# A change to a kernel

A Trainium2 kernel in Tile for eight cores. Each change is traced through the code before it is run; then its result is given, and at the end why.

## The inputs

From the reference program:

~~~python
kernel_name = 'mk_seq_preln_d1_jaxref_r8_d3fe8d'
~~~

The reference program's inputs, by name, type and shape, before any split over the cores:

~~~text
L0_attn_x: bfloat16 [2, 2048, 128]
L0_attn_Wq: bfloat16 [128, 128]
L0_attn_bq: bfloat16 [128]
L0_attn_Wk: bfloat16 [128, 128]
L0_attn_bk: bfloat16 [128]
L0_attn_Wv: bfloat16 [128, 1024]
L0_attn_bv: bfloat16 [1024]
L0_attn_gamma: bfloat16 [128]
L0_attn_beta: bfloat16 [128]
L0_ffn_Wg: bfloat16 [128, 8]
L0_ffn_bg: bfloat16 [8]
L0_ffn_W0: bfloat16 [8, 128, 512]
L0_ffn_b0: bfloat16 [8, 512]
L0_ffn_W1: bfloat16 [8, 128, 512]
L0_ffn_b1: bfloat16 [8, 512]
L0_ffn_W2: bfloat16 [8, 512, 128]
L0_ffn_b2: bfloat16 [8, 128]
~~~

## The kernel

This version passes the check below. Lines that stand in the diff are not repeated here, as marked.

~~~python
import concourse.bass as bass
import concourse.tile as tile
from concourse import mybir
from concourse.masks import make_identity
F32 = mybir.dt.float32
BF16 = mybir.dt.bfloat16
F16 = mybir.dt.float16
U32 = mybir.dt.uint32
AF = mybir.ActivationFunctionType
OP = mybir.AluOpType
AX = mybir.AxisListType
EPS = 1e-5
SHIFT = 7.0
def input_shard_spec():
    hp = ("core_b", "hbm")
    return {
        "L0_attn_x": ("core_a", None, None),
        "L0_attn_Wq": (None, hp),
        "L0_attn_bq": (hp,),
        "L0_attn_Wk": (None, hp),
        "L0_attn_bk": (hp,),
        "L0_attn_Wv": (None, hp),
        "L0_attn_bv": (hp,),
    }
def kernel(tc, ins, outs):
    nc = tc.nc
    x = ins["L0_attn_x"]
    out = outs[0]
    pe, dve, act, pool, sp = nc.tensor, nc.vector, nc.scalar, nc.gpsimd, nc.sync
    import contextlib
    with contextlib.ExitStack() as st:
        cst = st.enter_context(tc.sbuf_pool(name="cst", bufs=1))
        wrk = st.enter_context(tc.sbuf_pool(name="wrk", bufs=2))
        ppool = st.enter_context(tc.sbuf_pool(name="pp", bufs=3))
        psS = st.enter_context(tc.psum_pool(name="psS", bufs=2))
# ... lines 36 to 59 stand in the diff
        w1b = cst.tile([128, 8, 512], BF16, name="w1b")
        w0b = cst.tile([128, 8, 512], BF16, name="w0b")
        W0, W1, W2 = ins["L0_ffn_W0"], ins["L0_ffn_W1"], ins["L0_ffn_W2"]
        wg = cst.tile([128, 8], BF16, name="wg")
        wgb = cst.tile([128, 8], BF16, name="wgb")
        b2 = cst.tile([8, 128], BF16, name="b2")
        sp.dma_start(out=w1s[0:127], in_=W1[:, 0:127, :].rearrange("e d h -> d e h"))
        sp.dma_start(out=w1b[0:127], in_=W1[:, 127:128, :].rearrange("e o h -> o e h").broadcast_to([127, 8, 512]))
        sp.dma_start(out=w0s[0:127], in_=W0[:, 0:127, :].rearrange("e d h -> d e h"))
# ... lines 69 to 167 stand in the diff
            for n in ns:
                dve.bn_stats(stt_[:, n, :], xt[:, n, :])
            for n in ns:
                dve.bn_aggr(mv[:, n, :], stt_[:, n, :])
# ... lines 172 to 247 stand in the diff
            dve.reciprocal(rec[:], pv[:, :, 16])
# ... lines 249 to 255 stand in the diff
            dve.bn_aggr(m2[:], bs[:])
            ve = wrk.tile([128, 1], F32, name="ve")
# ... lines 258 to 274 stand in the diff
            lgs = wrk.tile([128, 8], F32, name="lgs")
            dve.tensor_copy(lgs[:], lg[:])
# ... lines 277 to 312 stand in the diff
                g = psP.tile([128, 512], F32, name="g", tag="g")[:]
                h = psP.tile([128, 512], F32, name="h", tag="h")[:]
# ... lines 315 to 322 stand in the diff
                    hc = wrk.tile([128, 512], BF16, name="hc")
                    act.copy(hc[:], h)
                    dve.tensor_tensor(uu[:], sl[:], hc[:], OP.mult)
                else:
                    dve.tensor_tensor(uu[:], sl[:], h, OP.mult)
            else:
                t = wrk.tile([128, 512], F32, name="t")
                act.activation(t[:], g, AF.Tanh, scale=0.5)
                s = wrk.tile([128, 512], F32, name="s")
                dve.scalar_tensor_tensor(s[:], t[:], 1.0, g, OP.add, OP.mult)
                dve.tensor_tensor(uu[:], s[:], h, OP.mult)
            d[("u", e)] = uu
        def ffn_down(un, e):
            d = ST[un]
            uu = d.pop(("u", e))
            y = psP.tile([128, 128], F32, name="yt", tag="y")
            for j in range(4):
                pe.matmul(y[:], uu[:, j * 128 : j * 128 + 128], w2s[:, e, j, :], start=(j == 0), stop=(j == 3))
            acc = d["x1"]
            if e == 7:
                acc = cst.tile([128, 128], BF16, name=f"res{un}")
                d["res"] = acc
            dve.scalar_tensor_tensor(acc[:], y[:], d["cc"][:, e : e + 1], d["x1"][:], OP.mult, OP.add)
        outr = out[:, :, :].rearrange("b s d -> (b s) d").rearrange("(r h p u) d -> h u p r d", r=8, h=2, u=2)
        def send(un):
            hl, u = un // 2, un % 2
            res = ST[un]["res"]
            ev = cst.tile([128, 8, 128], BF16, name=f"ev{un}")
            with tc.collective(replica_groups=[list(range(8))], shared_outs=[ev[:]], sems=1) as cc:
                (recv,) = cc.sems
# ... lines 353 to 418 stand in the diff
~~~

## The check

Each version is built for the chip and then run in the instruction-level simulator with its race detector on. The run must end, and the outputs must be finite and agree with the reference within bounds. A version can fail by a data race, a semaphore race, a deadlock, NaN or inf, wrong values, a read of memory that it has not written, or a refusal by the build. The simulator fills memory that was never written with NaN and refuses most reads of bytes that still belong to an earlier tile. Tile gives a tile its slot at its first write; tiles of one tag take their slots in the order in which the code first writes them, while other ready work may be reordered; a deadlock over slots is found when the kernel is built. The race detector takes semaphore waits and drains, with what follows from them, as order. Queue order serves between TensorE's matmuls and transposes, except in the row-tile case below; on another engine it does not order a compute instruction's write after an earlier compute instruction's read, whatever the distance. It also counts as data races, when nothing orders them, two engines on one PSUM bank and 32-partition quadrant, reads included; two matmuls from different row tiles of one tiling mode into one bank and quadrant; and two Pool instructions in which different Q7 cores both read or both write the same 16 partitions, the cores being counted from each operand's start partition. A wait on an engine's compute instruction covers its earlier compute instructions. Most reads of SBUF or PSUM bytes last written under another tensor's name are refused, padding included.

## Change 1, to the kernel above

~~~diff
--- before.py
+++ after.py
@@ -36,24 +36,29 @@
         psP = st.enter_context(tc.psum_pool(name="psP", bufs=1))
         xt = cst.tile([128, 16, 128], BF16, name="xt")
         xsrc = x[0].rearrange("(p n) d -> p n d", n=16)
-        wqkv = cst.tile([128, 2, 32], BF16, name="wqkv")
+        wr = cst.tile([128, 3, 32], BF16, name="wr")
         wv = cst.tile([128, 256], BF16, name="wv")
         gb = cst.tile([128, 2], BF16, name="gb")
-        brow = cst.tile([1, 32 + 256], BF16, name="brow")
+        bqp = cst.tile([1, 2, 32], BF16, name="bqp")
+        bvr = cst.tile([1, 256], BF16, name="bvr")
         xr = cst.tile([128, 2, 2, 128], BF16, name="xr")
+        dve.memset(wr[:], 0.0)
+        dve.memset(bqp[:], 0.0)
         sp.dma_start(out=xt[:, 0:4, :], in_=xsrc[:, 0:4, :])
-        act.dma_start(out=wqkv[:, 0, :], in_=ins["L0_attn_Wk"][:, :])
-        pool.dma_start(out=gb[:, 0:1], in_=ins["L0_attn_gamma"][:].rearrange("(p o) -> p o", o=1))
-        sp.dma_start(out=wqkv[:, 1, :], in_=ins["L0_attn_Wq"][:, :])
-        pool.dma_start(out=gb[:, 1:2], in_=ins["L0_attn_beta"][:].rearrange("(p o) -> p o", o=1))
-        sp.dma_start(out=brow[:, 0:32], in_=ins["L0_attn_bq"][:].rearrange("(o c) -> o c", o=1))
+        act.dma_start(out=wr[:, 0, :], in_=ins["L0_attn_Wk"][:, :])
+        with nc.allow_non_contiguous_dma("padded heads"):
+            for h in range(2):
+                act.dma_start(out=wr[:, 1 + h, h * 16 : h * 16 + 16], in_=ins["L0_attn_Wq"][:, h * 16 : h * 16 + 16])
+        sp.dma_start(out=gb[:, 0:1], in_=ins["L0_attn_gamma"][:].rearrange("(p o) -> p o", o=1))
         sp.dma_start(out=xt[:, 4:8, :], in_=xsrc[:, 4:8, :])
-        sp.dma_start(out=brow[:, 32:288], in_=ins["L0_attn_bv"][:].rearrange("(o c) -> o c", o=1))
+        sp.dma_start(out=gb[:, 1:2], in_=ins["L0_attn_beta"][:].rearrange("(p o) -> p o", o=1))
+        for h in range(2):
+            sp.dma_start(out=bqp[:, h, h * 16 : h * 16 + 16], in_=ins["L0_attn_bq"][h * 16 : h * 16 + 16].rearrange("(o c) -> o c", o=1))
         sp.dma_start(out=wv[:], in_=ins["L0_attn_Wv"][:, :])
         sp.dma_start(out=xt[:, 8:16, :], in_=xsrc[:, 8:16, :])
+        sp.dma_start(out=bvr[:], in_=ins["L0_attn_bv"][:].rearrange("(o c) -> o c", o=1))
         pid = sp.partition_id()
         xrows = x[0][bass.ds((pid % 4) * 512, 512), :]
-        sp.dma_start(out=xr[:], in_=xrows.rearrange("(h p u) d -> p h u d", h=2, u=2))
         w1s = cst.tile([128, 8, 512], BF16, name="w1s")
         w0s = cst.tile([128, 8, 512], BF16, name="w0s")
         w2s = cst.tile([128, 8, 4, 128], BF16, name="w2s")
@@ -69,99 +74,100 @@
         sp.dma_start(out=w0b[0:127], in_=W0[:, 127:128, :].rearrange("e o h -> o e h").broadcast_to([127, 8, 512]))
         sp.dma_start(out=w1s[127:128, :, :], in_=ins["L0_ffn_b1"][:, :].unsqueeze(0))
         sp.dma_start(out=w0s[127:128, :, :], in_=ins["L0_ffn_b0"][:, :].unsqueeze(0))
+        sp.dma_start(out=xr[:], in_=xrows.rearrange("(h p u) d -> p h u d", h=2, u=2))
         sp.dma_start(out=wg[0:127], in_=ins["L0_ffn_Wg"][0:127, :])
+        sp.dma_start(out=wgb[0:127], in_=ins["L0_ffn_Wg"][127:128, :].broadcast_to([127, 8]))
         sp.dma_start(out=wg[127:128], in_=ins["L0_ffn_bg"][:].unsqueeze(0))
         sp.dma_start(out=b2[:], in_=ins["L0_ffn_b2"][:, :])
         sp.dma_start(out=w2s[:], in_=W2[:, :, :].rearrange("e (j p) d -> p e j d", p=128))
+        scr = cst.tile([128, 1], F32, name="scr")
         zz = cst.tile([128, 512], BF16, name="zz")
-        dve.memset(zz[:], 0.0)
-        scr = cst.tile([128, 1], F32, name="scr")
+        idb = cst.tile([128, 128], BF16, name="idb")
+        idf = cst.tile([128, 128], F32, name="idf")
+        amat = cst.tile([128, 128], F32, name="amat")
+        gw = cst.tile([128, 128], F32, name="gw")
+        wvf = cst.tile([128, 32], F32, name="wvf")
+        bvs = cst.tile([1, 32], F32, name="bvs")
+        ones1 = cst.tile([1, 128], F32, name="ones1")
+        oneb = cst.tile([1, 1], BF16, name="oneb")
+        mhalf = cst.tile([128, 8], F32, name="mhalf")
+        ebase = cst.tile([128, 1], F32, name="ebase")
+        vall = cst.tile([128, 16, 2, 17], F16, name="vall")
+        iota = cst.tile([128, 8], F32, name="iota")
+        kT = cst.tile([128, 2048], BF16, name="kT")
+        qT = [cst.tile([128, 2048], BF16, name=f"qT{h}") for h in range(2)]
+        xff = [cst.tile([128, 128], F32, name=f"xff{u}") for u in range(4)]
+        dve.memset(idb[:], 0.0)
+        pool.affine_select(out=idb[:], in_=idb[:], compare_op=OP.not_equal, fill=1.0, base=0, pattern=[[-1, 128]], channel_multiplier=1)
         dve.memset(scr[:], 1.0)
         act.activation(scr[:], scr[:], AF.Sqrt)
-        for _ in range(14):
-            wm = psP.tile([128, 512], F32, name="wm", tag="y")
-            pe.matmul(wm[:], zz[:, 0:128], zz[:], start=True, stop=True)
-        idb = cst.tile([128, 128], BF16, name="idb")
-        idf = cst.tile([128, 128], F32, name="idf")
-        make_identity(nc, idf[:])
-        dve.tensor_copy(idb[:], idf[:])
-        amat = cst.tile([128, 128], F32, name="amat")
-        dve.tensor_scalar(amat[:], idf[:], idf[:, 127:128], None, OP.subtract)
-        wx = cst.tile([128, 416], F32, name="wx")
-        dve.memset(wx[:], 0.0)
-        bmat = cst.tile([128, 128], F32, name="bmat")
-        pool.memset(bmat[:], 0.0)
-        e127 = cst.tile([1, 128], F32, name="e127")
-        pool.memset(e127[:], 0.0)
-        pool.memset(e127[:, 127:128], 1.0)
-        mhalf = cst.tile([128, 8], F32, name="mhalf")
+        dve.memset(zz[:], 0.0)
+        for j in range(6):
+            wm = psP.tile([128, 512], F32, name="wm", tag=("y", "h")[j % 2])
+            for _ in range(2):
+                pe.matmul(wm[:], zz[:, 0:128], zz[:], start=True, stop=True)
+        dve.memset(kT[96:128, :], 1.0)
+        dve.memset(qT[0][96:128, 0:1024], -4.0 * SHIFT / 32.0)
+        dve.tensor_copy(idf[:], idb[:])
+        dve.tensor_scalar(amat[:], idf[:], 1.0 / 128.0, None, OP.subtract)
+        pool.memset(oneb[:], 1.0)
+        pool.memset(ones1[:], 1.0)
         pool.memset(mhalf[:], -0.5)
-        vall = cst.tile([128, 16, 2, 17], F16, name="vall")
-        pool.memset(vall[:], 1.0)
-        iota = cst.tile([128, 8], F32, name="iota")
-        for e in range(8):
-            pool.memset(iota[:, e : e + 1], float(e))
-        xff = [cst.tile([128, 128], F32, name=f"xff{u}") for u in range(4)]
-        for u in range(4):
-            pool.memset(xff[u][:], 1.0)
-        kT = cst.tile([128, 2048], BF16, name="kT")
-        qT = [cst.tile([128, 2048], BF16, name=f"qT{h}") for h in range(2)]
-        pool.memset(kT[96:128, :], 1.0)
-        pool.memset(qT[0][96:128, :], -4.0 * SHIFT / 32.0)
-        pool.memset(qT[1][96:128, :], -4.0 * SHIFT / 32.0)
+        pool.memset(ebase[:], 2.718281828459045)
+        pool.memset(vall[:, 0:8], 1.0)
         pool.memset(wgb[:], 0.0)
-        wraw = cst.tile([128, 96], F32, name="wraw")
-        gw = cst.tile([128, 96], F32, name="gw")
-        bsum = cst.tile([1, 64], F32, name="bsum")
-        wxh = cst.tile([128, 416], BF16, name="wxh")
-        wxl = cst.tile([128, 416], BF16, name="wxl")
         gbf = cst.tile([128, 2], F32, name="gbf")
-        wps = psP.tile([128, 96], F32, name="wps", tag="pv")
-        def prep_w():
-            dve.tensor_copy(gbf[:], gb[:])
-            dve.tensor_copy(wraw[:, 0:64], wqkv[:].rearrange("p a c -> p (a c)"))
-            dve.tensor_reduce(wraw[:, 64:96], wv[:].rearrange("p (c k) -> p c k", k=8), AX.X, OP.add)
-            dve.tensor_copy(bmat[:, 127:128], gbf[:, 1:2])
-            dve.tensor_scalar(gw[:], wraw[:], gbf[:, 0:1], None, OP.mult)
-            pool.tensor_copy(bsum[:, 0:32], brow[:, 0:32])
-            dve.tensor_reduce(bsum[:, 32:64], brow[:, 32:288].rearrange("p (c k) -> p c k", k=8), AX.X, OP.add)
-            pe.matmul(wps[:], amat[:], gw[:], start=True, stop=False)
-            pe.matmul(wps[:, 32:96], bmat[:], wraw[:, 32:96], start=False, stop=False)
-            pe.matmul(wps[:, 32:96], e127[:], bsum[:], start=False, stop=True)
-            act.copy(wx[:, 0:96].rearrange("p (r c) -> p r c", r=3), wps[:, 0:32].unsqueeze(1).broadcast_to([128, 3, 32]))
-            for h in range(2):
-                o = 128 + h * 128
-                act.copy(
-                    wx[:, o : o + 96].rearrange("p (r c) -> p r c", r=3)[:, :, h * 16 : h * 16 + 16],
-                    wps[:, 32 + h * 16 : 48 + h * 16].unsqueeze(1).broadcast_to([128, 3, 16]),
-                )
-            act.copy(wx[:, 384:416], wps[:, 64:96])
-            dve.tensor_copy(wxh[:], wx[:])
-            dve.tensor_tensor(wxl[:], wx[:], wxh[:], OP.subtract)
-        xnh = cst.tile([128, 16, 128], BF16, name="xnh")
-        xnl = cst.tile([128, 16, 128], BF16, name="xnl")
-        xf = cst.tile([128, 16, 128], F32, name="xf")
-        xTh = cst.tile([128, 2048], BF16, name="xTh")
-        xTl = cst.tile([128, 2048], BF16, name="xTl")
+        wh = cst.tile([128, 3, 96], BF16, name="wh")
+        wvh = cst.tile([128, 32], BF16, name="wvh")
+        wvl = cst.tile([128, 32], BF16, name="wvl")
+        wr3 = cst.tile([128, 2, 96], BF16, name="wr3")
+        bq3 = cst.tile([1, 2, 96], BF16, name="bq3")
+        wl = cst.tile([128, 3, 96], BF16, name="wl")
+        qb = cst.tile([128, 2], F32, name="qb")
+        bvb = cst.tile([128, 32], F32, name="bvb")
+        xrb = cst.tile([128, 2, 2, 128], F32, name="xrb")
+        xT = cst.tile([128, 2048], BF16, name="xT")
+        Rb = cst.tile([96, 2048], F32, name="Rb")
         stt_ = cst.tile([128, 16, 6], F32, name="bnst")
         mv = cst.tile([128, 16, 2], F32, name="mv")
         vv = cst.tile([128, 16], F32, name="vv")
         rr = cst.tile([128, 16], F32, name="rr")
-        def proj(dst, wo, c, late=False):
-            sl = slice(c * 512, c * 512 + 512)
-            if late:
-                ps = psP.tile([128, 512], F32, name="ps", tag="h")
-            else:
-                ps = psS.tile([128, 1024], F32, name="S", tag="S")
-            pe.matmul(ps[:, 0:512], wxh[:, wo : wo + 128], xTh[:, sl], start=True, stop=False)
-            pe.matmul(ps[:, 0:512], wxl[:, wo : wo + 128], xTh[:, sl], start=False, stop=False)
-            pe.matmul(ps[:, 0:512], wxh[:, wo : wo + 128], xTl[:, sl], start=False, stop=True)
-            if late:
-                dve.tensor_copy(dst[0:96, sl], ps[0:96, 0:512])
-            else:
-                act.copy(dst[0:96, sl], ps[0:96, 0:512])
-            lo = slice(64, 96) if wo == 0 else slice(32, 64)
-            dve.tensor_tensor(dst[lo, sl], ps[lo, 0:512], dst[lo, sl], OP.subtract)
+        wps = {}
+        def prep_w1():
+            dve.tensor_copy(gbf[:], gb[:])
+            dve.tensor_scalar(gw[:, 0:96], wr[:].rearrange("p a c -> p (a c)"), gbf[:, 0:1], None, OP.mult)
+            wps["k"] = psP.tile([128, 128], F32, name="wps", tag="pv")
+            pe.matmul(wps["k"][:, 0:96], amat[:], gw[:, 0:96], start=True, stop=True)
+            rep = wps["k"][:, 0:96].rearrange("p (a c) -> p a c", a=3).unsqueeze(2).broadcast_to([128, 3, 3, 32])
+            act.copy(wh[:].rearrange("p a (r c) -> p a r c", r=3), rep)
+            dve.tensor_tensor(wl[:].rearrange("p a (r c) -> p a r c", r=3), rep, wh[:].rearrange("p a (r c) -> p a r c", r=3), OP.subtract)
+        def prep_qb():
+            dve.tensor_copy(wr3[:].rearrange("p a (r c) -> p a r c", r=3), wr[:, 1:3, :].unsqueeze(2).broadcast_to([128, 2, 3, 32]))
+            dve.tensor_copy(bq3[:].rearrange("p a (r c) -> p a r c", r=3), bqp[:].unsqueeze(2).broadcast_to([1, 2, 3, 32]))
+            t = psP.tile([128, 2], F32, name="qbp", tag="y")
+            for h in range(2):
+                pe.matmul(t[0:96, h : h + 1], wr3[:, h, :], gb[:, 1:2],
+                          start=(h == 0), stop=False, skip_group_check=True)
+                pe.matmul(t[0:96, h : h + 1], bq3[:, h, :], oneb[:],
+                          start=False, stop=(h == 1), skip_group_check=True)
+            dve.tensor_copy(qb[0:96, :], t[0:96, :])
+        def prep_v():
+            dve.tensor_reduce(wvf[:], wv[:].rearrange("p (c k) -> p c k", k=8), AX.X, OP.add)
+            dve.tensor_scalar(gw[:, 96:128], wvf[:], gbf[:, 0:1], None, OP.mult)
+            t = psP.tile([128, 32], F32, name="wvp", tag="pv")
+            pe.matmul(t[:], amat[:], gw[:, 96:128], start=True, stop=True)
+            dve.tensor_copy(wvh[:], t[:])
+            dve.tensor_tensor(wvl[:], t[:], wvh[:], OP.subtract)
+        def prep_bv():
+            dve.tensor_reduce(bvs[:], bvr[:].rearrange("p (c k) -> p c k", k=8), AX.X, OP.add)
+            t = psP.tile([128, 32], F32, name="bvp", tag="y")
+            pe.matmul(t[:], gbf[:, 1:2].broadcast_to([128, 128]), wvf[:], start=True, stop=False)
+            pe.matmul(t[:], ones1[:], bvs[:], start=False, stop=True)
+            dve.tensor_copy(bvb[:], t[:])
+            for h in range(2):
+                dve.tensor_tensor(
+                    xrb[:, h].rearrange("p u (a b) -> p (u a) b", b=16), xr[:, h].rearrange("p u (a b) -> p (u a) b", b=16),
+                    bvb[:, h * 16 : h * 16 + 16].unsqueeze(1).broadcast_to([128, 16, 16]), OP.add)
         def stats(c):
             ns = range(4 * c, 4 * c + 4)
             cs = slice(4 * c, 4 * c + 4)
@@ -172,76 +178,99 @@
             dve.tensor_scalar(vv[:, cs], mv[:, cs, 1], 1.0 + EPS, EPS * EPS, OP.mult, OP.add)
             if c < 2:
                 act.activation(vv[:, cs], vv[:, cs], AF.Sqrt)
-                dve.reciprocal(rr[:, cs], vv[:, cs])
             else:
                 pool.tensor_tensor(rr[:, cs], vv[:, cs], mhalf[:, 0:4], OP.pow)
-        def norm(c):
+        def rstd(c):
+            cs = slice(4 * c, 4 * c + 4)
+            dve.reciprocal(rr[:, cs], vv[:, cs])
+        def trans(c, eng):
+            th = psP.tile([128, 512], BF16, name="th", tag="g")
+            for k in range(4):
+                pe.transpose(th[:, k * 128 : k * 128 + 128], xt[:, 4 * c + k, :], idb[:])
+            eng(xT[:, c * 512 : c * 512 + 512], th[:])
+        def rbc(c, eng):
+            rp = psP.tile([128, 512], F32, name="rp", tag="h")
+            for k in range(4):
+                n = 4 * c + k
+                pe.transpose(rp[0:96, k * 128 : k * 128 + 128], rr[:, n : n + 1].broadcast_to([128, 96]), idf[:])
+            eng(Rb[:, c * 512 : c * 512 + 512], rp[0:96, :])
+        def proj_mm(j, c, ps):
+            sl = slice(c * 512, c * 512 + 512)
+            pe.matmul(ps[0:96, :], wh[:, j, :], xT[:, sl], start=True, stop=False)
+            pe.matmul(ps[0:96, :], wl[:, j, :], xT[:, sl], start=False, stop=True)
+        def proj_tmp(c, ps):
+            tmp = wrk.tile([96, 512], F32, name="ptmp", tag="ptmp", bufs=3)
+            dve.tensor_tensor(tmp[:], ps[0:96, :], Rb[:, c * 512 : c * 512 + 512], OP.mult)
+            return tmp
+        def proj_hi(j, c, tmp, eng):
+            sl = slice(c * 512, c * 512 + 512)
+            if j == 0:
+                (act.copy if eng is act else eng.tensor_copy)(kT[0:96, sl], tmp[:])
+            elif eng is act:
+                act.activation(qT[j - 1][0:96, sl], tmp[:], AF.Identity, bias=qb[0:96, j - 1 : j])
+            else:
+                eng.tensor_scalar(qT[j - 1][0:96, sl], tmp[:], qb[0:96, j - 1 : j], None, OP.add)
+        def proj_lo(j, c, tmp, eng):
+            sl = slice(c * 512, c * 512 + 512)
+            if j == 0:
+                eng.tensor_tensor(kT[64:96, sl], tmp[64:96, :], kT[64:96, sl], OP.subtract)
+            else:
+                dst = qT[j - 1][32:64, sl]
+                eng.scalar_tensor_tensor(dst, tmp[32:64, :], qb[32:64, j - 1 : j], dst, OP.add, OP.subtract)
+        def proj_all(j, c, tag, hi, lo):
+            ps = psP.tile([128, 512], F32, name="pj", tag=tag)
+            proj_mm(j, c, ps)
+            tmp = proj_tmp(c, ps)
+            proj_hi(j, c, tmp, hi)
+            proj_lo(j, c, tmp, lo)
+        def vproj(c, tag):
             ns = range(4 * c, 4 * c + 4)
             cs = slice(4 * c, 4 * c + 4)
-            for n in ns:
-                dve.tensor_scalar(xf[:, n, :], xt[:, n, :], mv[:, n, 0:1], rr[:, n : n + 1], OP.subtract, OP.mult)
-            dve.memset(xf[:, cs, 127:128], 1.0)
-            dve.tensor_copy(xnh[:, cs, :], xf[:, cs, :])
-            (dve if c == 0 else pool).tensor_tensor(xnl[:, cs, :], xf[:, cs, :], xnh[:, cs, :], OP.subtract)
-            th = psP.tile([128, 512], BF16, name="th", tag="g")
-            tl = psP.tile([128, 512], BF16, name="tl", tag="h")
-            for k, n in enumerate(ns):
-                pe.transpose(th[:, k * 128 : k * 128 + 128], xnh[:, n, :], idb[:])
-            act.copy(xTh[:, c * 512 : c * 512 + 512], th[:])
-            for k, n in enumerate(ns):
-                last = pe.transpose(tl[:, k * 128 : k * 128 + 128], xnl[:, n, :], idb[:])
-            if c < 1:
-                dve.tensor_copy(xTl[:, c * 512 : c * 512 + 512], tl[:])
-            else:
-                act.copy(xTl[:, c * 512 : c * 512 + 512], tl[:])
-        def vproj(c):
-            ns = range(4 * c, 4 * c + 4)
-            cs = slice(4 * c, 4 * c + 4)
-            vp = psP.tile([128, 4, 32], F32, name="vp", tag="y")
+            vp = psP.tile([128, 4, 32], F32, name="vp", tag=tag)
             for k, n in enumerate(ns):
                 tsl = slice(n * 128, n * 128 + 128)
-                pe.matmul(vp[:, k, :], xTh[:, tsl], wxh[:, 384:416], start=(k == 0), stop=False, skip_group_check=True)
-                pe.matmul(vp[:, k, :], xTh[:, tsl], wxl[:, 384:416], start=False, stop=False, skip_group_check=True)
-                pe.matmul(vp[:, k, :], xTl[:, tsl], wxh[:, 384:416], start=False, stop=(k == 3), skip_group_check=True)
-            dve.tensor_copy(vall[:, cs, :, 0:16], vp[:].rearrange("p k (h c) -> p k h c", h=2))
+                pe.matmul(vp[:, k, :], xT[:, tsl], wvh[:], start=(k == 0), stop=False, skip_group_check=True)
+                pe.matmul(vp[:, k, :], xT[:, tsl], wvl[:], start=False, stop=(k == 3), skip_group_check=True)
+            dve.tensor_tensor(vall[:, cs, :, 0:16], vp[:].rearrange("p k (h c) -> p k h c", h=2),
+                              rr[:, cs].unsqueeze(2).unsqueeze(3).broadcast_to([128, 4, 2, 16]), OP.mult)
         wgf = cst.tile([128, 8], F32, name="wgf")
         b2f = cst.tile([8, 128], F32, name="b2f")
         b2g = cst.tile([8, 128], F32, name="b2g")
-        def prep_experts():
-            sp.dma_start(out=wgb[0:127], in_=ins["L0_ffn_Wg"][127:128, :].broadcast_to([127, 8]))
-            for e in range(8):
-                for ws, wb in ((w1s, w1b), (w0s, w0b)):
-                    pool.tensor_tensor(ws[0:127, e, :], ws[0:127, e, :], wb[0:127, e, :], OP.subtract)
-                if e == 0:
-                    pool.tensor_tensor(wgf[:], wg[:], wgb[:], OP.subtract)
-                    pool.tensor_scalar(b2f[:], b2[:], 2.0, None, OP.mult)
-                    pool.tensor_copy(b2g[:], b2[:])
+        def prep_expert(e):
+            for ws, wb in ((w1s, w1b), (w0s, w0b)):
+                pool.tensor_tensor(ws[0:127, e, :], ws[0:127, e, :], wb[0:127, e, :], OP.subtract)
+        def prep_gate():
+            pool.tensor_tensor(wgf[:], wg[:], wgb[:], OP.subtract)
+            pool.tensor_scalar(b2f[:], b2[:], 2.0, None, OP.mult)
+            pool.tensor_copy(b2g[:], b2[:])
         P_ = {}
-        def step_qk(un, i, half=None):
+        S_ = {}
+        PV = {}
+        ST = {}
+        def qk(un, st):
             hl, u = un // 2, un % 2
             s = psS.tile([128, 1024], F32, name="S", tag="S")
-            cols = range(2) if half is None else (half,)
-            w = 512 * len(cols)
-            for k, c in enumerate(cols):
+            for k, (i, c) in enumerate(st):
                 o = u * 1024 + c * 512
                 pe.matmul(s[:, k * 512 : k * 512 + 512], kT[:, i * 128 : i * 128 + 128], qT[hl][:, o : o + 512], start=True, stop=True)
+            S_[(un, tuple(st))] = s
+        def ex(un, st):
+            s = S_.pop((un, tuple(st)))
             p = ppool.tile([128, 1024], F16, name="p", tag="p")
-            act.activation(p[:, 0:w], s[:, 0:w], AF.Exp, scale=0.25)
-            P_[(un, i, half)] = p
-        PV = {}
-        def step_pv(un, i, half=None):
+            act.activation(p[:], s[:], AF.Exp, scale=0.25)
+            P_[(un, tuple(st))] = p
+        def pvs(un, st, stop=False):
             hl = un // 2
             first = un not in PV
             if first:
                 PV[un] = psP.tile([128, 8, 17], F32, name="pvt", tag="pv")
             pv = PV[un]
-            p = P_.pop((un, i, half))
-            for k in range(8 if half is None else 4):
-                s8 = k + (4 * half if half is not None else 0)
-                pe.matmul(pv[:, s8, :], p[:, k * 128 : k * 128 + 128], vall[:, i, hl, :],
-                          start=(first and k == 0), stop=(i == 15), skip_group_check=True)
-        ST = {}
-        def ffn_pre(un):
+            p = P_.pop((un, tuple(st)))
+            for k, (i, c) in enumerate(st):
+                for m in range(4):
+                    pe.matmul(pv[:, c * 4 + m, :], p[:, k * 512 + m * 128 : k * 512 + m * 128 + 128], vall[:, i, hl, :],
+                              start=(first and k == 0 and m == 0), stop=stop, skip_group_check=True)
+        def pre_a(un):
             hl, u = un // 2, un % 2
             pv = PV.pop(un)
             rec = wrk.tile([128, 8], F32, name="rec")
@@ -249,7 +278,7 @@
             x1 = wrk.tile([128, 128], F32, name="x1")
             x1v = x1[:].rearrange("p (a b) -> p a b", a=8)
             dve.tensor_tensor(x1v, pv[:, :, 0:16], rec[:].unsqueeze(2).broadcast_to([128, 8, 16]), OP.mult)
-            dve.tensor_tensor(x1[:], x1[:], xr[:, hl, u, :], OP.add)
+            dve.tensor_tensor(x1[:], x1[:], xrb[:, hl, u, :], OP.add)
             bs = wrk.tile([128, 6], F32, name="bs")
             m2 = wrk.tile([128, 2], F32, name="m2")
             dve.bn_stats(bs[:], x1[:])
@@ -258,17 +287,19 @@
             dve.tensor_scalar(ve[:], m2[:, 1:2], EPS, None, OP.add)
             rs = wrk.tile([128, 1], F32, name="rs")
             pool.tensor_tensor(rs[:], ve[:], mhalf[:, 0:1], OP.pow)
+            ST[un] = dict(x1=x1, m2=m2, rs=rs)
+        def pre_b(un):
+            d = ST[un]
             xn = xff[un]
-            dve.tensor_scalar(xn[:], x1[:], m2[:, 0:1], rs[:], OP.subtract, OP.mult)
-            dve.memset(xn[:, 127:128], 1.0)
+            dve.tensor_scalar(xn[:, 0:127], d["x1"][:, 0:127], d["m2"][:, 0:1], d["rs"][:], OP.subtract, OP.mult)
             tp = psP.tile([128, 128], F32, name="tp", tag="y")
             pe.transpose(tp[:], xn[:], idf[:])
             xTb = wrk.tile([128, 128], BF16, name="xTb")
             xTf = wrk.tile([128, 128], F32, name="xTf")
             dve.tensor_copy(xTb[:], tp[:])
             dve.tensor_copy(xTf[:], tp[:])
-            ST[un] = dict(x1=x1, xTb=xTb, xTf=xTf)
-        def ffn_gate(un):
+            d["xTb"], d["xTf"] = xTb, xTf
+        def gate_a(un):
             d = ST[un]
             lg = psP.tile([128, 8], F32, name="lg", tag="y")
             pe.matmul(lg[:], d["xTf"][:], wgf[:], start=True, stop=True)
@@ -277,36 +308,41 @@
             m8 = wrk.tile([128, 8], F32, name="m8")
             i8 = wrk.tile([128, 8], U32, name="i8")
             dve.max(m8[:], lgs[:])
+            df = wrk.tile([128, 1], F32, name="df")
+            dve.tensor_tensor(df[:], m8[:, 1:2], m8[:, 0:1], OP.subtract)
+            e_ = wrk.tile([128, 1], F32, name="ex")
+            pool.tensor_tensor(e_[:], ebase[:], df[:], OP.pow)
             dve.max_index(i8[:], m8[:], lgs[:])
             idx = wrk.tile([128, 2], F32, name="idx")
             dve.tensor_copy(idx[:], i8[:, 0:2])
-            df = wrk.tile([128, 1], F32, name="df")
-            dve.tensor_tensor(df[:], m8[:, 1:2], m8[:, 0:1], OP.subtract)
-            ex = wrk.tile([128, 1], F32, name="ex")
-            act.activation(ex[:], df[:], AF.Exp)
+            d["ex"], d["idx"] = e_, idx
+        def gate_b(un):
+            d = ST[un]
+            e_, idx = d["ex"], d["idx"]
             sm = wrk.tile([128, 1], F32, name="sm")
-            dve.tensor_scalar(sm[:], ex[:], 1.0, 2.0 if un < 3 else 1.0, OP.add, OP.mult)
+            dve.tensor_scalar(sm[:], e_[:], 1.0, 2.0 if un < 3 else 1.0, OP.add, OP.mult)
             w1 = wrk.tile([128, 1], F32, name="w1")
             dve.reciprocal(w1[:], sm[:])
             w2 = wrk.tile([128, 1], F32, name="w2")
-            dve.tensor_tensor(w2[:], w1[:], ex[:], OP.mult)
+            dve.tensor_tensor(w2[:], w1[:], e_[:], OP.mult)
             c1 = wrk.tile([128, 8], F32, name="c1")
             cc = wrk.tile([128, 8], F32, name="cc")
             dve.tensor_scalar(c1[:], iota[:], idx[:, 0:1], w1[:], OP.is_equal, OP.mult)
             dve.tensor_scalar(cc[:], iota[:], idx[:, 1:2], w2[:], OP.is_equal, OP.mult)
             dve.tensor_tensor(cc[:], cc[:], c1[:], OP.add)
+            d["cc"] = cc
+        def gate_c(un):
+            d = ST[un]
             ct = psP.tile([8, 128], F32, name="ct", tag="y")
-            pe.transpose(ct[:], cc[:], idf[:])
+            pe.transpose(ct[:], d["cc"][:], idf[:])
             cts = wrk.tile([8, 128], F32, name="cts")
             dve.tensor_copy(cts[:], ct[:])
             bp = psP.tile([128, 128], F32, name="bp", tag="y")
             pe.matmul(bp[:], cts[:], (b2f if un < 3 else b2g)[:], start=True, stop=True)
             dve.tensor_tensor(d["x1"][:], d["x1"][:], bp[:], OP.add)
-            d["cc"] = cc
         def ffn_up(un, e):
             d = ST[un]
-            last = un == 3
-            if last:
+            if un == 3:
                 gh = psS.tile([128, 1024], F32, name="S", tag="S")
                 g, h = gh[:, 0:512], gh[:, 512:1024]
             else:
@@ -315,8 +351,12 @@
             for ps, w in ((g, w1s), (h, w0s)):
                 for j in range(4):
                     pe.matmul(ps[:, j * 128 : j * 128 + 128], w[:, e, j * 128 : j * 128 + 128], d["xTb"][:], start=(j == 0), stop=(j == 3), skip_group_check=True)
+            d[("gh", e)] = (g, h)
+        def ffn_nl(un, e):
+            d = ST[un]
+            g, h = d.pop(("gh", e))
             uu = wrk.tile([128, 512], BF16, name="uu")
-            if last:
+            if un == 3:
                 sl = wrk.tile([128, 512], BF16, name="sl")
                 act.activation(sl[:], g, AF.Silu)
                 if e % 2 == 1:
@@ -353,66 +393,145 @@
                 cc.remote_dma_broadcast_einops(ev[:], res[:], remote_sem=recv, repeat="R p f -> S p R f")
                 cc.wait_inc(recv, 16, acquire=[ev[:]])
             sp.dma_start(out=outr[hl, u], in_=ev[:])
-        def ffn_piece(un, i):
-            if i == 1:
-                ffn_pre(un)
-            elif i == 2:
-                ffn_gate(un)
-            if i >= 2 and i < 10:
-                ffn_up(un, i - 2)
-            if i >= 3 and i < 11:
-                ffn_down(un, i - 3)
-            if i == 11:
-                send(un)
+        ET = mybir.EngineType
+        st.enter_context(tc.manual_schedule(engines={ET.PE, ET.Activation, ET.DVE, ET.Pool}))
+        acp, dcp = act.copy, dve.tensor_copy
         stats(0)
-        prep_w()
+        trans(0, acp)
+        prep_w1()
+        prep_qb()
+        rstd(0)
+        rbc(0, acp)
+        s0 = psS.tile([128, 1024], F32, name="S", tag="S")
+        proj_mm(0, 0, s0[:, 0:512])
+        proj_mm(1, 0, s0[:, 512:1024])
+        tk = proj_tmp(0, s0[:, 0:512])
+        tq = proj_tmp(0, s0[:, 512:1024])
+        proj_hi(1, 0, tq, act)
+        proj_hi(0, 0, tk, act)
+        proj_lo(1, 0, tq, pool)
+        proj_lo(0, 0, tk, dve)
+        trans(1, acp)
         stats(1)
-        norm(0)
-        proj(kT, 0, 0)
-        proj(qT[0], 128, 0)
-        norm(1)
-        vproj(0)
-        for i in range(4):
-            step_qk(0, i, 0)
-        proj(kT, 0, 1)
-        proj(qT[0], 128, 1)
-        for i in range(4):
-            step_pv(0, i, 0)
+        rstd(1)
+        act.activation(scr[:], scr[:], AF.Exp)
+        A = [[(0, 0), (1, 0)], [(2, 0), (3, 0)], [(0, 1), (1, 1)], [(2, 1), (3, 1)]]
+        F = [[(i, 0), (i, 1)] for i in range(16)]
+        qk(0, A[0])
+        qk(0, A[1])
+        ex(0, A[0])
+        rbc(1, acp)
+        prep_v()
+        ps1 = psP.tile([128, 512], F32, name="pj", tag="y")
+        proj_mm(1, 1, ps1)
+        tq = proj_tmp(1, ps1)
+        proj_hi(1, 1, tq, dve)
+        proj_lo(1, 1, tq, dve)
+        ex(0, A[1])
+        qk(0, A[2])
+        vproj(0, "y")
+        qk(0, A[3])
+        ex(0, A[2])
+        proj_all(0, 1, "h", dve, pool)
+        pvs(0, A[0])
+        pvs(0, A[1])
+        trans(2, acp)
         stats(2)
-        norm(2)
-        vproj(1)
-        for i in range(4):
-            step_qk(0, i, 1)
-            step_pv(0, i, 1)
-        proj(kT, 0, 2)
+        ex(0, A[3])
+        qk(0, F[4])
+        rbc(2, acp)
+        vproj(1, "y")
+        pvs(0, A[2])
+        pvs(0, A[3])
+        qk(0, F[5])
+        ex(0, F[4])
+        pool.memset(vall[:, 8:16], 1.0)
+        proj_all(0, 2, "h", dve, pool)
+        trans(3, dcp)
         stats(3)
-        step_qk(0, 4)
-        norm(3)
-        prep_experts()
-        for i in range(5, 8):
-            step_qk(0, i)
-            step_pv(0, i - 1)
-        vproj(2)
-        proj(kT, 0, 3, late=True)
+        pvs(0, F[4])
+        qk(0, F[6])
+        ex(0, F[5])
+        rbc(3, dcp)
+        vproj(2, "y")
+        pvs(0, F[5])
+        qk(0, F[7])
+        ex(0, F[6])
+        proj_all(0, 3, "h", dve, pool)
+        pvs(0, F[6])
+        dve.memset(qT[0][96:128, 1024:2048], -4.0 * SHIFT / 32.0)
+        dve.memset(qT[1][96:128, :], -4.0 * SHIFT / 32.0)
+        for u in range(4):
+            pool.memset(xff[u][:, 127:128], 1.0)
+        for e in range(8):
+            pool.memset(iota[:, e : e + 1], float(e))
+        prep_gate()
+        extra = {8: lambda: vproj(3, "y"), 9: lambda: proj_all(1, 2, "g", dve, dve), 10: lambda: proj_all(1, 3, "h", dve, dve),
+                 11: prep_bv, 12: lambda: proj_all(2, 0, "g", dve, dve), 13: lambda: proj_all(2, 1, "h", dve, dve)}
         for i in range(8, 16):
-            step_qk(0, i)
-            step_pv(0, i - 1)
-            if i == 9:
-                vproj(3)
-            if i == 10:
-                proj(qT[0], 128, 2, late=True)
-            if i == 11:
-                proj(qT[0], 128, 3, late=True)
-        for un in range(1, 4):
-            for i in range(16):
-                step_qk(un, i)
-                if i > 0:
-                    step_pv(un, i - 1)
-                else:
-                    step_pv(un - 1, 15)
-                ffn_piece(un - 1, i)
-                if un == 1 and i in (11, 12, 13, 14):
-                    proj(qT[1], 256, i - 11, late=True)
-        step_pv(3, 15)
-        for i in range(16):
-            ffn_piece(3, i)
+            qk(0, F[i])
+            ex(0, F[i - 1])
+            prep_expert(i - 8) if i < 14 else None
+            pvs(0, F[i - 1])
+            if i in extra:
+                extra[i]()
+        G = [(un, i) for un in range(1, 4) for i in range(16)]
+        ev = {}
+        def at(g, f, *a):
+            ev.setdefault(g, []).append((f, a))
+        for un in range(3):
+            o = 16 * (un + 1)
+            at(o, pre_a, un)
+            at(o + 1, pre_b, un)
+            at(o + 2, gate_a, un)
+            at(o + 3, gate_b, un)
+            at(o + 4, gate_c, un)
+            for e in range(8):
+                at(o + 2 + 2 * e, ffn_up, un, e)
+                at(o + 2 + 2 * e, ffn_nl, un, e)
+                at(o + 4 + 2 * e, ffn_down, un, e)
+            at(o + 19, send, un)
+        at(17, prep_expert, 6)
+        at(19, prep_expert, 7)
+        at(21, lambda: proj_all(3 - 1, 2, "y", dve, dve))
+        at(23, lambda: proj_all(3 - 1, 3, "y", dve, dve))
+        def run(evs, kinds):
+            for f, a in evs:
+                if f in kinds:
+                    f(*a)
+        seq = [(0, F[15])] + [(un, F[i]) for un, i in G]
+        qk(*seq[1])
+        for k in range(48):
+            g = 16 + k
+            evs = ev.get(g, [])
+            ex(*seq[k])
+            pvs(*seq[k], stop=(seq[k][1] is F[15]))
+            for f, a in evs:
+                if f in (pre_a, ffn_up, ffn_nl):
+                    f(*a)
+            if k + 2 < len(seq):
+                qk(*seq[k + 2])
+            for f, a in evs:
+                if f not in (pre_a, ffn_up, ffn_nl):
+                    f(*a)
+        ex(*seq[48])
+        pvs(*seq[48], stop=True)
+        pre_a(3)
+        for g in range(64, 68):
+            for f, a in ev.get(g, []):
+                f(*a)
+            if g == 64:
+                pre_b(3)
+        ffn_up(3, 0)
+        gate_a(3)
+        ffn_up(3, 1)
+        ffn_nl(3, 0)
+        gate_b(3)
+        gate_c(3)
+        for e in range(8):
+            ffn_down(3, e)
+            if e + 1 < 8:
+                ffn_nl(3, e + 1)
+            if e + 2 < 8:
+                ffn_up(3, e + 2)
+        send(3)
~~~

### Trace

**1. Inventory of the diff.**
- Loads: `wqkv` and `brow` become `wr` [128,3,32], `bqp` and `bvr`; `wr` and `bqp` are zeroed, then loaded. `xr` moves later. A new SP load fills `wgb[0:127]`.
- Setup: `idb` by select, `amat` = I − 1/128, memsets spread over DVE and Pool, `wgb` memset kept.
- Weight preparation: `prep_w1`, `prep_qb`, `prep_v`, `prep_bv`; PSUM tags `pv` and `y`.
- Projection: raw `xT`, broadcast rstd `Rb`, `ptmp` (3 slots), tags `g`, `h`, `y`, `S`.
- `prep_experts` splits into `prep_expert` and `prep_gate`; its `wgb` load is gone from there.
- Attention takes step lists; the FFN is split into `pre_a/b`, `gate_a/b/c`, `ffn_up/nl/down`.
- The tail becomes a manual schedule for PE, Activation, DVE and Pool.

**2. PSUM space and slots.** `psS` holds 2 × 1024 fp32, which is 4 banks. `psP` has tags `y`, `h`, `g`, `pv` with one bank each, so the total is 8 of 8. Every new tile (`qbp`, `wvp`, `bvp`, `rp`, `pj`) uses one of these tags and fits 2 KiB. SBUF loses `xf`, `xnh`, `xnl`, `xTh`, `xTl`, `wx` and gains `xT`, `Rb`, `ptmp`, `xrb`, so it shrinks.

**3. Can the manual order deadlock on `S`?** `s0` takes slot 0 and is freed by both `proj_tmp` calls. A[0] takes slot 1 and A[1] slot 0. `qk(0, A[2])` follows `ex(0, A[0])` in the text, and `qk(0, A[3])` follows `ex(0, A[1])`. In the middle, `qk(0, F[8])` needs F[6], whose `ex` stands before it. In the late loop `ex(*seq[k])` precedes `qk(*seq[k + 2])`. In the last unit `ffn_up(3, e + 2)` follows `ffn_nl(3, e)`. No cycle appears.

**4. Tag `pv` across units.** `PV[0]` ends at k=0 with `stop`, and `pre_a(0)` is issued in that same trip (g=16). `PV[1]` is first written at k=1, and its wait is on DVE work already issued. The last unit calls `pre_a(3)` right after its final `pvs`. This holds.

**5. Are the projections still the same algebra?** `amat` is symmetric, so `amat.T @ gw` centres the gamma-scaled weights; x·W' times rstd is then the normalised projection. `wh + wl` recovers the weights and `xT` is exact bf16. The K bias adds a constant per query and cancels in softmax. The Q bias enters through `qb`, and the V bias through `xrb`, because the probabilities sum to one. Rows 0:32, 32:64 and 64:96 give kh·qh, kh·ql and kl·qh; rows 96:128 give −28, which times 0.25 is −7. The values agree.

**6. The `qbp` flags.** Column 0 opens with `start=(h == 0)`; column 1 starts without it. The Trainium skill's PSUM page states that `first_mm` clears the bits of the whole 2 KiB bank over the written quadrants. Column 1's bit is therefore clear, its first matmul overwrites, and its second adds. The result is right.

**7. Reads before writes.** `vall[:, 0:8]` is set before `vproj(0)`, and `vall[:, 8:16]` before `vproj(2)`. `qT[0][96:128, 1024:2048]` and `qT[1][96:128, :]` are set before `qk` of units 1 and 2. `proj_all(2, 2)` and `(2, 3)` run at g=21 and 23, while unit 3's first `qk` is at k=31 (g=47). `xff` column 127 and `iota` are set before `pre_b(0)`. Nothing unwritten is read on these paths.

**8. Pool operands starting at partitions 32 and 64.** `proj_lo(1, 0, tq, pool)` writes `qT[0][32:64]` and `proj_lo(0, 1, ...)` writes `kT[64:96]`, so cores 0 and 1 serve partitions that full-width memsets give to cores 2 to 5. Could that pair count as a race? No printed line orders the `wgb` memset before `proj_lo`. The removed code put `pool.memset(kT[96:128, :], 1.0)` among full-width Pool memsets without a data dependency, and it passed, so either Tile adds the wait or such disjoint bytes are not counted. That is evidence rather than proof; a residual B risk stays open.

**9. Who writes `wgb` last?** Before the change the order was `pool.memset(wgb[:], 0.0)`, then inside `prep_experts` the load `sp.dma_start(out=wgb[0:127], in_=ins["L0_ffn_Wg"][127:128, :]...)`, then the subtraction. After it, the load stands among the first SP loads, just after `wg[0:127]`, while the context line `pool.memset(wgb[:], 0.0)` remains further down, after `pool.memset(vall[:, 0:8], 1.0)`. No later line loads `wgb`.

Tile orders the two overlapping writes as the code does: load first, memset second. Pool waits for the load and then zeroes all 128 partitions. There is no race, only lost data.

**10. What the zeros do.** `prep_gate` computes `wgf = wg - wgb`, now simply `wg`. The FFN input `xn` holds normalised features 0..126 and a 1.0 in column 127, with row 127 of `wg` holding the bias. Feature 127 is minus the sum of the others, so it can enter only through subtracting Wg[127] from rows 0..126. With zeros, every logit lacks x127·Wg[127, e]. For a token with x127 = 1, each expert's logit shifts by its own Wg[127, e].

`m8`, `i8`, `ex` and `cc` follow from these logits. Both gate weights are off for almost every token, and tokens whose second and third logits are close get another expert. Nothing becomes NaN. The experts themselves keep their subtraction through `w1b` and `w0b`, so the fault is in the routing alone.

**11. Remaining FFN order.** `gate_c(un)` is registered at o+4 before `ffn_down(un, 0)` at the same g, so `x1` has its bias and `cc` is ready. `uu` has two slots and `ffn_down` trails by one step. For unit 2, `ffn_down(2, 7)` runs at g=66 and `send` at 67, inside `range(64, 68)`. This closes.

**12. Weighing.** The `wgb` overwrite happens on every schedule and reaches all four units' gates. The Pool core question is only possible. The run should end with finite outputs whose expert weights and some expert choices are wrong. The forecast is wrong values; the remaining doubts are whether the bound tolerates the lost term and whether the Pool pair is reported first.

Verdict before the run: it gives wrong values (chance of passing: 7 in 100).

### Result

The version was refused by the build.

~~~text
ValueError: I-277: Engine Pool is invalid for TensorScalarPtr instruction. Must be DVE. A scalar_tensor_tensor runs only on the Vector engine (DVE), and the compiler refuses the program. Use nc.vector.scalar_tensor_tensor
~~~

## Trying a fix

The message refuses a `scalar_tensor_tensor` on Pool; only DVE may run it. `proj_lo` issues `eng.scalar_tensor_tensor` whenever `j` is not 0. The new call `proj_lo(1, 0, tq, pool)` takes that branch. Every other printed call with `j` of 1 or 2 passes `dve`, and the Pool calls with `j == 0` use `tensor_tensor`. A repair can put this one operation on DVE; changing the call leaves the helper and the other Pool work alone. Steps 9 and 10 also hold: the early load of `wgb[0:127]` is overwritten by the later `pool.memset(wgb[:], 0.0)`, which would show once the build succeeds. The memset has to precede the load, and still zero row 127, which `prep_gate` reads.

~~~diff
--- before.py
+++ after.py
@@ -77,4 +77,5 @@
         sp.dma_start(out=xr[:], in_=xrows.rearrange("(h p u) d -> p h u d", h=2, u=2))
         sp.dma_start(out=wg[0:127], in_=ins["L0_ffn_Wg"][0:127, :])
+        pool.memset(wgb[:], 0.0)
         sp.dma_start(out=wgb[0:127], in_=ins["L0_ffn_Wg"][127:128, :].broadcast_to([127, 8]))
         sp.dma_start(out=wg[127:128], in_=ins["L0_ffn_bg"][:].unsqueeze(0))
@@ -116,5 +117,4 @@
         pool.memset(ebase[:], 2.718281828459045)
         pool.memset(vall[:, 0:8], 1.0)
-        pool.memset(wgb[:], 0.0)
         gbf = cst.tile([128, 2], F32, name="gbf")
         wh = cst.tile([128, 3, 96], BF16, name="wh")
@@ -410,5 +410,5 @@
         proj_hi(1, 0, tq, act)
         proj_hi(0, 0, tk, act)
-        proj_lo(1, 0, tq, pool)
+        proj_lo(1, 0, tq, dve)
         proj_lo(0, 0, tk, dve)
         trans(1, acp)
~~~

No printed path then sends `scalar_tensor_tensor` to Pool. DVE still waits for the ScalarE write of `qT[0]`, and no tile or slot is added. The load of `wgb` now follows its memset, so the gate subtracts the right row. What remains is whatever the build refusal hid: the manual order, the Pool subtraction on `kT[64:96]` with its core numbering, or a numeric bound. A pass is somewhat more likely than not. Chance of passing: 66 in 100.

The patched version passed the check.

The run confirms the patch: the version builds and passes (it was not run on a chip). Moving the call to DVE cures the refusal. It gives up Pool's share of this pair: both chunk 0 `proj_lo` calls now queue on DVE. Giving `proj_lo(0, 0, tk, dve)` to Pool instead would keep one there, as its branch is a `tensor_tensor`. No run tested the `wgb` reordering alone, so its need rests on the code.

## Why change 1 failed

The deciding rule is the builder's, given by the message: this operation runs only on the Vector engine. Before the change `proj` took no engine parameter and issued its subtraction as `dve.tensor_tensor`.

The second fault has a rule of its own: of two overlapping writes the later one in the code remains. The starting kernel loaded `wgb` inside `prep_experts`, after the memset.

On a chip. The build refuses this version, so no program exists and nothing reaches a chip.

The trace in hindsight. Step 8 quoted `proj_lo(1, 0, tq, pool)` but weighed only its partitions. It did not open the branch that `j` = 1 selects, and so left unchecked whether Pool may run that instruction.

Steps 9 and 10 describe a real overwrite of `wgb`: load first, memset second, no later load. The patched version does not have it. Its wrong values were not seen in a run, because the build stopped first. Step 12's forecast that the run should end with finite but wrong outputs was therefore false.

Step 8's doubt about Pool cores is not borne out by the check: the patched version still has Pool `proj_lo` calls on `kT[64:96, sl]`, through `proj_all`, beside full-width Pool memsets.

To carry over. Where a helper takes the engine as a parameter and branches to different instructions, list the instruction and engine of every call and check that the builder accepts the pair; scalar_tensor_tensor is accepted on the Vector engine only. Where a load is moved earlier, check that a memset of the same tile does not now follow it.
